# A change to a kernel

A Trainium2 kernel in Tile for eight cores. Each change is traced through the code before it is run; then its result is given, and at the end why.

## The reference

~~~python
import numpy as np
import jax
import jax.numpy as jnp
def _softmax(x, axis=-1):
    return jax.nn.softmax(x, axis=axis)
def _gelu(x):
    return jax.nn.gelu(x, approximate=True)
def _silu(x):
    return jax.nn.silu(x)
def _sigmoid(x):
    return jax.nn.sigmoid(x)
def _layernorm(x, axis=-1, eps=1e-05):
    m = jnp.mean(x, axis=axis, keepdims=True)
    v = jnp.var(x, axis=axis, keepdims=True)
    return (x - m) / jnp.sqrt(v + eps)
def _scatter_add(tgt, idx, src, axis=0):
    return tgt.at[idx].add(src)
def _segment_sum(src, seg, n):
    return jax.ops.segment_sum(src, seg, n)
kernel_name = 'mk_macaron_d1_jaxref_r4_55c593'
def setup_float32(seed: int=0):
    np.random.seed(seed)
    _w = jnp.asarray
    def _L0_attn_setup():
        import jax, jax.numpy as jnp
        import numpy as np
        B, L, D = (4, 512, 512)
        E, N, DT, DC = (1024, 16, 128, 4)
        EPS = 1e-05
        key = jax.random.key(0)
        ks = jax.random.split(key, 12)
        s = lambda k, shape, scale: jax.random.normal(k, shape, jnp.float32) * scale
        return {'x': jax.random.normal(ks[0], (B, L, D), jnp.float32), 'norm_w': jnp.ones((D,), jnp.float32), 'W_skip': s(ks[1], (E, D), 0.02), 'W_in': s(ks[2], (E, D), 0.02), 'conv_w': s(ks[3], (E, 1, DC), 0.1), 'conv_b': jnp.zeros((E,), jnp.float32), 'Wd1': s(ks[4], (DT, E), 0.02), 'Wd2': s(ks[5], (E, DT), 0.02), 'bd2': jnp.zeros((E,), jnp.float32), 'WB': s(ks[6], (N, E), 0.02), 'WC': s(ks[7], (N, E), 0.02), 'A_log': s(ks[8], (E, N), 0.5), 'W_D': jnp.ones((E,), jnp.float32), 'W_out': s(ks[9], (D, E), 0.02)}
    _L0_attn_in = _L0_attn_setup()
    def _L0_ffn_setup():
        import jax, jax.numpy as jnp
        import numpy as np
        def _sparsify_2to4(h):
            B, S, I = h.shape
            g = h.reshape(B, S, I // 4, 4)
            a = jnp.abs(g)
            _, idx = jax.lax.top_k(a, 2)
            pos = jnp.arange(4)
            mask = (pos == idx[..., 0:1]) | (pos == idx[..., 1:2])
            return (g * mask.astype(g.dtype)).reshape(B, S, I)
        key = jax.random.key(0)
        k1, k2, k3, k4 = jax.random.split(key, 4)
        B, S, H, I = (4, 512, 512, 2048)
        x = jax.random.normal(k1, (B, S, H), dtype=jnp.float32)
        w_gate = jax.random.normal(k2, (H, I), dtype=jnp.float32) / np.sqrt(H)
        w_up = jax.random.normal(k3, (H, I), dtype=jnp.float32) / np.sqrt(H)
        w_down = jax.random.normal(k4, (I, H), dtype=jnp.float32) / np.sqrt(I)
        return {'x': x, 'w_gate': w_gate, 'w_up': w_up, 'w_down': w_down}
    _L0_ffn_in = _L0_ffn_setup()
    _d = {'L0_attn_x': _L0_attn_in['x'], 'L0_attn_norm_w': _L0_attn_in['norm_w'], 'L0_attn_W_skip': _L0_attn_in['W_skip'], 'L0_attn_W_in': _L0_attn_in['W_in'], 'L0_attn_conv_w': _L0_attn_in['conv_w'], 'L0_attn_conv_b': _L0_attn_in['conv_b'], 'L0_attn_Wd1': _L0_attn_in['Wd1'], 'L0_attn_Wd2': _L0_attn_in['Wd2'], 'L0_attn_bd2': _L0_attn_in['bd2'], 'L0_attn_WB': _L0_attn_in['WB'], 'L0_attn_WC': _L0_attn_in['WC'], 'L0_attn_A_log': _L0_attn_in['A_log'], 'L0_attn_W_D': _L0_attn_in['W_D'], 'L0_attn_W_out': _L0_attn_in['W_out'], 'L0_ffn_w_gate': _L0_ffn_in['w_gate'], 'L0_ffn_w_up': _L0_ffn_in['w_up'], 'L0_ffn_w_down': _L0_ffn_in['w_down']}
    _x0 = _d['L0_attn_x']
    _d['L0_attn_x'] = jax.random.normal(jax.random.fold_in(jax.random.key(0), 1), (8, 512, 512), dtype=_x0.dtype)
    del _x0
    return _d
def reference_float32(L0_attn_x, L0_attn_norm_w, L0_attn_W_skip, L0_attn_W_in, L0_attn_conv_w, L0_attn_conv_b, L0_attn_Wd1, L0_attn_Wd2, L0_attn_bd2, L0_attn_WB, L0_attn_WC, L0_attn_A_log, L0_attn_W_D, L0_attn_W_out, L0_ffn_w_gate, L0_ffn_w_up, L0_ffn_w_down):
    def _L0_attn_ref(x, norm_w, W_skip, W_in, conv_w, conv_b, Wd1, Wd2, bd2, WB, WC, A_log, W_D, W_out):
        import jax, jax.numpy as jnp
        import numpy as np
        B, L, D = (4, 512, 512)
        E, N, DT, DC = (1024, 16, 128, 4)
        EPS = 1e-05
        xn = x * jax.lax.rsqrt(jnp.mean(x * x, axis=-1, keepdims=True) + EPS) * norm_w
        skip = xn @ W_skip.T
        u = xn @ W_in.T
        uc = jax.lax.conv_general_dilated(u.transpose(0, 2, 1), conv_w, (1,), [(DC - 1, 0)], dimension_numbers=('NCH', 'OIH', 'NCH'), feature_group_count=E)
        u = jax.nn.silu(uc.transpose(0, 2, 1) + conv_b)
        delta = jax.nn.softplus(u @ Wd1.T @ Wd2.T + bd2)
        Bt = u @ WB.T
        Ct = u @ WC.T
        A = -jnp.exp(A_log)
        def step(h, inps):
            d_l, b_l, c_l, u_l = inps
            h = jnp.exp(d_l[..., None] * A) * h + (d_l * u_l)[..., None] * b_l[:, None, :]
            y_l = jnp.einsum('ben,bn->be', h, c_l)
            return (h, y_l)
        h0 = jnp.zeros((x.shape[0], E, N), u.dtype)
        _, ys = jax.lax.scan(step, h0, (delta.transpose(1, 0, 2), Bt.transpose(1, 0, 2), Ct.transpose(1, 0, 2), u.transpose(1, 0, 2)))
        y = ys.transpose(1, 0, 2)
        y = (y + u * W_D) * jax.nn.silu(skip)
        return y @ W_out.T
    def _L0_ffn_ref(x, w_gate, w_up, w_down):
        import jax, jax.numpy as jnp
        import numpy as np
        def _sparsify_2to4(h):
            B, S, I = h.shape
            g = h.reshape(B, S, I // 4, 4)
            a = jnp.abs(g)
            _, idx = jax.lax.top_k(a, 2)
            pos = jnp.arange(4)
            mask = (pos == idx[..., 0:1]) | (pos == idx[..., 1:2])
            return (g * mask.astype(g.dtype)).reshape(B, S, I)
        h = jax.nn.silu(jnp.einsum('bsh,hi->bsi', x, w_gate)) * jnp.einsum('bsh,hi->bsi', x, w_up)
        h_sparse = _sparsify_2to4(h)
        return jnp.einsum('bsi,ih->bsh', h_sparse, w_down)
    x = L0_attn_x
    x = x + 0.5 * _L0_ffn_ref(_layernorm(x, axis=-1), L0_ffn_w_gate, L0_ffn_w_up, L0_ffn_w_down)
    x = x + _L0_attn_ref(_layernorm(x, axis=-1), L0_attn_norm_w, L0_attn_W_skip, L0_attn_W_in, L0_attn_conv_w, L0_attn_conv_b, L0_attn_Wd1, L0_attn_Wd2, L0_attn_bd2, L0_attn_WB, L0_attn_WC, L0_attn_A_log, L0_attn_W_D, L0_attn_W_out)
    x = x + 0.5 * _L0_ffn_ref(_layernorm(x, axis=-1), L0_ffn_w_gate, L0_ffn_w_up, L0_ffn_w_down)
    return x
_drawn_inputs = setup_float32
def setup_float32(seed=0):
    import zlib
    import numpy as np
    out = dict(_drawn_inputs(seed))
    spreads = {'L0_attn_norm_w': (1.0, 0.2),
     'L0_attn_conv_b': (0.0, 0.1),
     'L0_attn_bd2': (0.0, 0.1),
     'L0_attn_W_D': (1.0, 0.2)}
    factors = {}
    for name, (base, spread) in spreads.items():
        noise = np.random.default_rng([zlib.crc32(name.encode()), seed]).standard_normal(out[name].shape)
        drawn = base * np.exp(spread * noise) if base else spread * noise
        out[name] = jnp.asarray(drawn.astype(out[name].dtype))
    for name, factor in factors.items():
        out[name] = (out[name] * factor).astype(out[name].dtype)
    return out
def setup_inputs():
    return {k: jnp.asarray(v).astype(jnp.bfloat16) for k, v in setup_float32(0).items()}
def reference(**inputs):
    out = reference_float32(**{k: v.astype(jnp.float32) for k, v in inputs.items()})
    return jax.tree.map(lambda v: v.astype(jnp.bfloat16), out)
~~~

## The kernel

This version passes the check below. Parts that the changes do not touch are left out, as marked.

~~~python
import contextlib
import concourse.bass as bass
import concourse.tile as tile
from concourse import mybir
A = mybir.AluOpType
F = mybir.ActivationFunctionType
BF = mybir.dt.bfloat16
F32 = mybir.dt.float32
F16 = mybir.dt.float16
U16 = mybir.dt.uint16
ENG = mybir.EngineType
P = 128
L, D, I, E, N, DT = 512, 512, 2048, 1024, 16, 128
H = L // 2
ET = E // P
HS = 16.0
EPS = 1e-5
NG = 4
# ... lines 19 to 22 left out
def kernel(tc, ins, outs):
# ... lines 24 to 26 left out
    with (
        tc.sbuf_pool(name="const", bufs=1, reuse_waits="tile") as cp,
        tc.sbuf_pool(name="wts", bufs=1, reuse_waits="tile") as wp,
        tc.sbuf_pool(name="res", bufs=1, reuse_waits="tile") as rp,
        contextlib.ExitStack() as early,
        tc.psum_pool(name="psb", bufs=1) as pp,
        tc.tile_pool(name="scr", bufs=1, space=bass.MemoryType.DRAM) as dp,
        tc.manual_schedule(engines={ENG.PE, ENG.Activation, ENG.DVE, ENG.Pool}),
    ):
        ep0 = early.enter_context(tc.sbuf_pool(name="early0", bufs=1, side="right", reuse_waits="tile"))
# ... lines 37 to 48 left out
        ident = cp.tile([P, P], BF, name="ident")
# ... lines 50 to 60 left out
        wg = [wp.tile([P, 4, 512], BF, name=f"wg{g}") for g in range(4)]
        wu = [wp.tile([P, 4, 512], BF, name=f"wu{g}") for g in range(4)]
# ... lines 63 to 86 left out
        ep = early.enter_context(tc.sbuf_pool(name="early", bufs=1, side="right", reuse_waits="tile"))
# ... lines 88 to 98 left out
        for t in range(ET):
            cs = slice(t * P, (t + 1) * P)
# ... lines 101 to 116 left out
        def wide(i):
            return PT[f"w{i}"][:]
        def bank(i):
            return PT[i][:]
        def ln_stats(src, sp, m, eps):
# ... lines 122 to 125 left out
            nc.vector.bn_stats(st[:], src[:, m, :])
            nc.vector.bn_aggr(mv[:], st[:])
            nc.gpsimd.tensor_scalar(ve[:], mv[:, 1:2], eps, None, A.add)
            nc.gpsimd.tensor_tensor(r[:], ve[:], mhalf[:], op=A.pow)
            return mv, r
        def ln_apply(src, dst, m, mvr):
            mv, r = mvr
            nc.vector.tensor_scalar(dst[:, m, :], src[:, m, :], mv[:, 0:1], r[:], A.subtract, A.mult)
        def pe_transpose(xln, b, m, strided):
            pt = bank(b).bitcast(BF)[:, 0 : 4 * P].rearrange("p (k c) -> p k c", k=4)
            for k in range(4):
                src = xln[:, m, k::4] if strided else xln[:, m, k * P : (k + 1) * P]
                nc.tensor.transpose(pt[:, k, :], src, ident[:])
            return pt
        def evac(pt, xT, m):
            nc.vector.tensor_copy(xT[:, :, m * P : (m + 1) * P], pt)
        rot = [0]
        def gu_mm(xT, g, c0, w, o=0):
            pts = []
            for w_ in (wg, wu):
                i = rot[0] % 3
                rot[0] += 1
                pt = wide(i)[:, :, o : o + w]
                for kk in range(4):
                    for k in range(4):
                        nc.tensor.matmul(
                            pt[:, kk, :], w_[g][:, k, kk::4],
                            xT[:, k, c0 : c0 + w], start=k == 0, stop=k == 3, skip_group_check=True,
                        )
                pts.append(pt)
            return pts
        def gu_post(fp, pts, hs, g, c0, w, fast):
            pg, pu = pts
            def tl(name, n, dt):
                return fp.tile([P, n, H], dt, name=name, tag=name, bufs=2)[:, :, 0:w]
            s = tl("s", 4, BF)
            nc.scalar.activation(s, pg, F.Silu)
            uv = tl("uv", 4, F16)
            nc.scalar.activation(uv, pu, F.Copy, scale=1.0 / HS)
            h = tl("h", 4, F16)
            nc.vector.tensor_tensor(h, uv, s, op=A.mult)
            key = tl("key", 4, U16)
            for kk in range(4):
                nc.vector.tensor_scalar(
                    key[:, kk, :], h[:, kk, :].bitcast(U16), 0x7FFC, 3 - kk, A.bitwise_and, A.bitwise_or
                )
            mx = tl("mx", 2, U16)
            mn = tl("mn", 2, U16)
            nc.vector.tensor_tensor(mx, key[:, 0:2, :], key[:, 2:4, :], op=A.max)
            nc.vector.tensor_tensor(mn, key[:, 0:2, :], key[:, 2:4, :], op=A.min)
            ta = tl("ta", 1, U16)
            tb = tl("tb", 1, U16)
            nc.vector.tensor_tensor(ta, mx[:, 0:1, :], mx[:, 1:2, :], op=A.min)
            nc.vector.tensor_tensor(tb, mn[:, 0:1, :], mn[:, 1:2, :], op=A.max)
            nc.vector.tensor_tensor(ta, ta, tb, op=A.max)
            mask = tl("mask", 4, F16)
            nc.vector.tensor_tensor(mask, key, ta.to_broadcast([P, 4, w]), op=A.is_ge)
            (nc.vector if fast else nc.gpsimd).tensor_tensor(hs[g][:, :, c0 : c0 + w], h, mask, op=A.mult)
        def gu(fp, xT, hs, g, c0, w, fast=False):
            gu_post(fp, gu_mm(xT, g, c0, w), hs, g, c0, w, fast)
        def down_mm(wd, hs, m, b, gs):
            po = bank(b)
            for g in gs:
                for kk in range(4):
                    nc.tensor.matmul(
                        po, hs[g][:, kk, m * P : (m + 1) * P], wd[:, g, kk, :],
                        start=g == 0 and kk == 0, stop=g == 3 and kk == 3, skip_group_check=True,
                    )
            return po
        ALL = range(4)
        f1ps = contextlib.ExitStack()
        with tc.sbuf_pool(name="f1", bufs=1, reuse_waits="tile") as fp:
            p6 = f1ps.enter_context(tc.psum_pool(name="psf1", bufs=1, reuse_waits="tile"))
            wides(p6, "f", 3)
            for i in range(14):
                nc.tensor.matmul(bank(6), warm[:, 0:P], warm[:], start=True, stop=True)
            xln = fp.tile([P, 4, D], BF, name="xln")
            xT = fp.tile([P, 4, L], BF, name="xT")
            hs = [fp.tile([P, 4, L], F16, name=f"hs{g}") for g in range(4)]
            def ln_half(hf):
                ms = (2 * hf, 2 * hf + 1)
                mvs = [ln_stats(x_sb, fp, m, EPS) for m in ms]
                for m, mvr in zip(ms, mvs):
                    ln_apply(x_sb, xln, m, mvr)
            def tr_half(hf):
                for m in (2 * hf, 2 * hf + 1):
                    evac(pe_transpose(xln, 6 + (m + 1) % 2, m, True), xT, m)
            ln_half(0)
            tr_half(0)
            pts0 = gu_mm(xT, 0, 0, H)
            ln_half(1)
            tr_half(1)
            nc.vector.tensor_scalar(negA[:], negA[:], -1.0, -1e-22, A.mult, A.min)
            def mk_dgc(t):
                nc.gpsimd.tensor_tensor(
                    dgc[:, t], ident[:].unsqueeze(1).to_broadcast([P, 4, P]),
                    praw["convw"][1][:, t, :].unsqueeze(2).to_broadcast([P, 4, P]), op=A.mult,
                )
            for g in ALL:
                pts = gu_mm(xT, g, 0, H) if g else pts0
                if g == 2:
                    for t, raw in praw.values():
                        nc.gpsimd.tensor_copy(t[:], raw[:])
                    nc.gpsimd.tensor_scalar(normw[:], normw[:], (1.0 + EPS) ** -0.5, None, A.mult)
# ... lines 230 to 232 left out
                gu_post(fp, pts, hs, g, 0, H, False)
            for g in ALL:
                pts = gu_mm(xT, g, H, H)
# ... lines 236 to 238 left out
                for W in (WinT, WskT):
                    nc.vector.tensor_scalar(W[:, g, :], W[:, g, :], normw[:, g : g + 1], None, A.mult)
                gu_post(fp, pts, hs, g, H, H, g == 3)
            xln2 = fp.tile([P, 4, D], BF, name="xln2")
            E2 = EPS * EPS / (1.0 + EPS)
            def evac_x1(m, po):
                nc.vector.scalar_tensor_tensor(x1[:, m, :], po, 0.5 * HS, x_sb[:, m, :], A.mult, A.add)
            po = [None] * 4
            po[0] = down_mm(wd, hs, 0, 6, ALL)
            evac_x1(0, po[0])
            mv0 = ln_stats(x1, fp, 0, E2)
            po[1] = down_mm(wd, hs, 1, 7, ALL)
            ln_apply(x1, xln2, 0, mv0)
            evac_x1(1, po[1])
            mv1 = ln_stats(x1, fp, 1, E2)
            f1ps.close()
            p6 = f1ps.enter_context(tc.psum_pool(name="psm1", bufs=1, reuse_waits="tile"))
            banks(p6, "m", range(6))
            def proj(t, cs):
                for k in range(4):
                    nc.tensor.matmul(
                        bank(2 + t % 4)[:, cs], WinT[:, k, t * P : (t + 1) * P], xT2[:, k, cs],
                        start=k == 0, stop=k == 3, skip_group_check=True,
                    )
            po[2] = down_mm(wd, hs, 2, 0, ALL)
            ln_apply(x1, xln2, 1, mv1)
            evac(pe_transpose(xln2, 6, 0, False), xT2, 0)
            evac_x1(2, po[2])
            mv2 = ln_stats(x1, fp, 2, E2)
            evac(pe_transpose(xln2, 7, 1, False), xT2, 1)
            ln_apply(x1, xln2, 2, mv2)
            down_mm(wd, hs, 3, 1, range(3))
            evac(pe_transpose(xln2, 6, 2, False), xT2, 2)
            po[3] = down_mm(wd, hs, 3, 1, [3])
            evac_x1(3, po[3])
            mv3 = ln_stats(x1, fp, 3, E2)
            ln_apply(x1, xln2, 3, mv3)
            for t in range(4):
                proj(t, slice(0, 3 * P))
            evac(pe_transpose(xln2, 7, 3, False), xT2, 3)
            for t in range(4):
                proj(t, slice(3 * P, L))
            nc.gpsimd.tensor_tensor(
                dgD[:], ident[:].unsqueeze(1).to_broadcast([P, ET, P]),
                praw["wD"][1][:].unsqueeze(2).to_broadcast([P, ET, P]), op=A.mult,
            )
        with tc.sbuf_pool(name="mam", bufs=1, reuse_waits="tile") as mp:
# ... lines 286 to 298 stand in the diff
            C2 = mp.tile([N, H], BF, name="C2")
            cbs = mp.tile([N, H], BF, name="cbs")
# ... lines 301 to 327 stand in the diff
            with tc.sbuf_pool(name="m1", bufs=1, reuse_waits="tile") as sp:
                p1 = bank(0)
                pBC = bank(1)[0 : 2 * N, :]
                ups = {}
                def conv(t):
                    up = ups[t]
                    last = t == ET - 1
                    pc = bank(6 + t % 2).rearrange("p (a k) -> p a k", a=2)
                    taps = [(0, 2, 1, 1), (0, 0, 1, 0), (1, 2, 0, 2), (1, 0, 0, 1)]
                    if last:
                        for c in (3, 1):
                            nc.tensor.matmul(
                                pc, dgc[:, t, c, :], up[:, :, (c + 1) // 2 : (c + 1) // 2 + H],
                                start=c == 3, stop=False, skip_group_check=True,
                            )
                    for i, (oh, c, ih, off) in enumerate(taps):
                        nc.tensor.matmul(
                            pc[:, oh, :], dgc[:, t, c, :], up[:, ih, off : off + H],
                            start=i == 0 and not last, stop=i == len(taps) - 1, skip_group_check=True,
                        )
                    src = pc
                    if not last:
                        src = sp.tile([P, 2, H], F32, name="cu", tag="cu", bufs=2)[:]
                        nc.vector.scalar_tensor_tensor(src, up[:, :, 2:], convw[:, t, 3:4], pc, A.mult, A.add)
                        nc.vector.scalar_tensor_tensor(src, up[:, :, 1 : 1 + H], convw[:, t, 1:2], src, A.mult, A.add)
                    nc.scalar.activation(
                        u[:, t, :].rearrange("p (a k) -> p a k", a=2), src, F.Silu, bias=convb[:, t : t + 1]
                    )
                def acc(t):
                    st, sp_ = t == 0, t == ET - 1
                    nc.tensor.matmul(p1, Wd1T[:, t, :], u[:, t, :], start=st, stop=sp_, skip_group_check=True)
                    nc.tensor.matmul(pBC, WBCT[:, t, :], u[:, t, :], start=st, stop=sp_, skip_group_check=True)
                for t in range(ET + 3):
                    if t < ET:
                        b = 2 + t % 4
                        if t >= 4:
                            proj(t, slice(0, L))
                        up = sp.tile([P, 2, H + 2], BF, name="up", tag="up", bufs=4)
                        ups[t] = up
                        nc.gpsimd.memset(up[:, :, 0:2], 0.0)
                        nc.scalar.copy(up[:, :, 2:], bank(b).rearrange("p (a k) -> p a k", a=2))
                    if 0 <= t - 1 < ET:
                        conv(t - 1)
                    if 0 <= t - 3 < ET:
                        acc(t - 3)
                BC = sp.tile([2 * N, L], BF, name="BC")
                d1 = sp.tile([P, L], BF, name="d1")
                nc.scalar.activation(tiny[:, 2:3], tiny[:, 0:1], F.Softplus)
                nc.vector.tensor_copy(d1[:], p1)
                nc.vector.tensor_copy(BC[:], pBC)
# ... lines 378 to 394 stand in the diff
                    t, k = i // 4, i % 4
                    nc.tensor.matmul(
                        bank(2 + t % 4), WskT[:, k, t * P : (t + 1) * P], xT2[:, k, :],
                        start=k == 0, stop=k == 3, skip_group_check=True,
                    )
                    if k == 3 and t < 6:
                        s_gt(t)
                def dview(t):
                    flat = dl[:, t].rearrange("p a s -> p (a s)")
                    return flat[:, 0 : 2 * (S + 1)].rearrange("p (a s) -> p a s", s=S + 1)[:, :, 0:H]
                def delta(t):
                    pd = bank(6 + t % 2)
                    nc.tensor.matmul(pd, Wd2T[:, t * P : (t + 1) * P], d1[:], start=True, stop=True, skip_group_check=True)
                    nc.scalar.activation(
                        dview(t), pd.rearrange("p (a k) -> p a k", a=2), F.Softplus, bias=bd2[:, t : t + 1]
                    )
                def dsum(t):
                    nc.gpsimd.tensor_tensor(dl[:, t, 2, 2 : H + 1], dl[:, t, 0, 1:H], dl[:, t, 1, 2 : H + 1], op=A.add)
                def dmul(t):
                    nc.vector.tensor_tensor(
                        du[:, t, :].rearrange("p (a k) -> p a k", a=2), dview(t),
                        u[:, t, :].rearrange("p (a k) -> p a k", a=2), op=A.mult,
                    )
                def skips(n):
                    pos[0] = min(4 * ET, pos[0] + n)
                    for i in range(pos[0] - n, pos[0]):
                        skip_mm(i)
                pos = [0]
                skips(3)
# ... lines 424 to 448 stand in the diff
                skips(2)
                nc.tensor.matmul(bank(1)[:, 0:H], ones16[:], cbs[:], start=True, stop=True, skip_group_check=True)
                nc.vector.tensor_copy(cbb[:], bank(1)[:, 0:H])
                for lb in range(2):
                    mk_dgB(lb, NG)
                skips(4)
                dmul(6)
                dmul(7)
                skips(4 * ET - pos[0])
                for t in range(6, ET):
                    s_gt(t)
            f1ps.close()
            early.close()
            with (
                tc.sbuf_pool(name="m3z", bufs=1, side="right", reuse_waits="tile") as zp,
                tc.sbuf_pool(name="m3", bufs=1, side="right", reuse_waits="tile") as sp,
            ):
                pyps = contextlib.ExitStack()
                pyp = pyps.enter_context(tc.psum_pool(name="pspy", bufs=1, reuse_waits="tile"))
                banks(pyp, "y", range(2))
                pbps = contextlib.ExitStack()
# ... lines 470 to 504 stand in the diff
                    nc.tensor.matmul(py[:, 0:H], ident[:], vt[t][:], start=False, stop=False, skip_group_check=True)
                def s_q(g):
                    t, n0 = g // GPT, (g % GPT) * NG
                    q = qt[g] = sp.tile([P, NG, H], BF, name="q", tag="q", bufs=2)
                    nc.vector.tensor_tensor(q[:], at[g][:, 1], bet[g][:], op=A.mult)
                def s_pb(g):
                    t, n0 = g // GPT, (g % GPT) * NG
                    q = qt[g]
                    pb = pbt_[g] = wide(g % 2)
# ... lines 514 to 520 stand in the diff
                        nc.tensor.matmul(pb[:, j : j + 2, :], ident[:], q[:, j : j + 2, :], start=False, stop=True, skip_group_check=True)
# ... lines 522 to 564 stand in the diff
                OB = (6, 7, 4, 5)
                def outproj(m, ts):
                    for t in ts:
                        nc.tensor.matmul(
                            bank(OB[m]), gt[:, t, m * P : (m + 1) * P], WoT[:, t, :],
                            start=t == 0, stop=t == ET - 1, skip_group_check=True,
# ... lines 571 to 628 stand in the diff
                outproj(0, [ET - 2])
                outproj(1, [ET - 2])
                outproj(2, range(2))
                outproj(0, [ET - 1])
                outproj(1, [ET - 1])
                outproj(2, range(2, ET))
                outproj(3, range(ET))
        with (
            tc.sbuf_pool(name="gath", bufs=1, reuse_waits="tile") as gp,
            tc.sbuf_pool(name="f2", bufs=1, reuse_waits="tile") as fp,
        ):
            mine = gp.tile([P, 4, D], BF, name="mine")
            pieces = [(0, 0, D), (1, 0, D), (2, 0, D), (3, 0, D // 2), (3, D // 2, D)]
            every = [gp.tile([P, 8, c1 - c0], BF, name=f"every{j}") for j, (m, c0, c1) in enumerate(pieces)]
            wd2 = fp.tile([P, 4, 4, D], BF, name="wd2")
            for g in range(4):
                nc.sync.dma_start(out=wd2[:, g, :, :], in_=wdr[g])
            xln = fp.tile([P, 4, D], BF, name="xlnb")
            xT = fp.tile([P, 4, L], BF, name="xTb")
            hs = [fp.tile([P, 4, L], F16, name=f"hsb{g}") for g in range(4)]
            mvs = {}
            def x1_add(m):
                nc.vector.scalar_tensor_tensor(x1[:, m, :], bank(OB[m]), 0.5, x1[:, m, :], A.mult, A.add)
            x1_add(0)
            mvs[0] = ln_stats(x1, fp, 0, EPS)
            x1_add(1)
            mvs[1] = ln_stats(x1, fp, 1, EPS)
            ln_apply(x1, xln, 0, mvs[0])
            evac(pe_transpose(xln, 6, 0, True), xT, 0)
            ln_apply(x1, xln, 1, mvs[1])
# ... lines 659 to 661 left out
            f2ps = contextlib.ExitStack()
            wides(f2ps.enter_context(tc.psum_pool(name="psf2", bufs=1, reuse_waits="tile")), "g", 3)
            rot[0] = 0
            with tc.collective(replica_groups=[list(range(8))], shared_outs=[e[:] for e in every], sems=5) as cc:
                orr = out.rearrange("r (m p two) d -> two m p r d", two=2, p=P)
                def finish(m, po):
                    for j, (m_, c0, c1) in enumerate(pieces):
                        if m_ != m:
                            continue
                        nc.vector.scalar_tensor_tensor(
                            mine[:, m, c0:c1], po[:, c0:c1], 0.5 * HS, x1[:, m, c0:c1], A.mult, A.add
                        )
                        inc = cc.remote_dma_broadcast_einops(
                            every[j][:], mine[:, m, c0:c1], remote_sem=cc.sems[j], repeat="R p f -> S p R f"
# ... lines 676 to 693 stand in the diff
                        finish(g - 2, down_mm(wd2, hs, g - 2, 6 + g % 2, ALL))
                for g in ALL:
                    pts = gu_mm(xT, g, H + P, P)
                    if g == 3:
                        finish(2, po)
                    gu_post(fp, pts, hs, g, H + P, P, True)
                    if g == 2:
                        po = down_mm(wd2, hs, 2, 6, ALL)
                down_mm(wd2, hs, 3, 7, range(3))
                finish(3, down_mm(wd2, hs, 3, 7, [3]))
            f2ps.close()
~~~

## The check

Each version is built for the chip and then run in the instruction-level simulator with its race detector on. The run must end, and the outputs must be finite and agree with the reference within bounds. A version can fail by a data race, a semaphore race, a deadlock, NaN or inf, wrong values, a read of memory that it has not written, or a refusal by the build. The simulator fills memory that was never written with NaN and refuses most reads of bytes that still belong to an earlier tile. Tile gives a tile its slot at its first write; tiles of one tag take their slots in the order in which the code first writes them, while other ready work may be reordered; a deadlock over slots is found when the kernel is built. The race detector takes semaphore waits and drains, with what follows from them, as order. Queue order serves between TensorE's matmuls and transposes, except in the row-tile case below; on another engine it does not order a compute instruction's write after an earlier compute instruction's read, whatever the distance. It also counts as data races, when nothing orders them, two engines on one PSUM bank and 32-partition quadrant, reads included; two matmuls from different row tiles of one tiling mode into one bank and quadrant; and two Pool instructions in which different Q7 cores both read or both write the same 16 partitions, the cores being counted from each operand's start partition. A wait on an engine's compute instruction covers its earlier compute instructions. Most reads of SBUF or PSUM bytes last written under another tensor's name are refused, padding included.

## Change 1, to the kernel above

~~~diff
--- before.py
+++ after.py
@@ -286,13 +286,13 @@
             u = mp.tile([P, ET, L], BF, name="u")
             gt = mp.tile([P, ET, L], BF, name="gt")
             dgB = mp.tile([P, 2, N, P], BF, name="dgB")
-            dgE = mp.tile([P, 2, N // 2, P], BF, name="dgE")
-            Bbc = mp.tile([P, N // 2, H], BF, name="Bbc")
-            Cbc = mp.tile([P, N, 2, H], BF, name="Cbc")
+            dgC = mp.tile([P, N, 2, 2, P], BF, name="dgC")
+            Bbc = mp.tile([P, N, H], BF, name="Bbc")
+            Cbc = mp.tile([P, NG, 2, H], BF, name="Cbc")
             cbb = mp.tile([P, H], BF, name="cbb")
             dl = mp.tile([P, ET, 3, S], BF, name="dl")
             du = mp.tile([P, ET, L], BF, name="du")
-            bt = mp.tile([P, 4, N], F32, name="bt")
+            bt = mp.tile([P, 6, 2 * N], F32, name="bt")
             nc.gpsimd.memset(dl[:, :, 0, H:], 0.0)
             nc.gpsimd.memset(dl[:, :, 2, 1:2], RESET)
             dut, vt = {}, {}
@@ -301,27 +301,30 @@
             def mk_dgB(lb, n0):
                 for n in range(n0, n0 + NG):
                     nc.vector.tensor_scalar(dgB[:, lb, n, :], ident[:], bt[:, 2 + lb, n : n + 1], None, A.mult)
+            def pool_diag(dst, src):
+                nc.gpsimd.tensor_tensor(
+                    dst, ident[:].unsqueeze(1).to_broadcast([P, NG, P]),
+                    src.unsqueeze(2).to_broadcast([P, NG, P]), op=A.mult,
+                )
             def pool_dgB(c):
                 for lb in range(2):
-                    nc.gpsimd.tensor_tensor(
-                        dgB[:, lb, c * NG : (c + 1) * NG, :], ident[:].unsqueeze(1).to_broadcast([P, NG, P]),
-                        bt[:, 2 + lb, c * NG : (c + 1) * NG].unsqueeze(2).to_broadcast([P, NG, P]), op=A.mult,
-                    )
-            def mk_dgE(c):
-                for lb in range(2):
-                    nc.gpsimd.tensor_tensor(
-                        dgE[:, lb, c * NG : (c + 1) * NG, :], ident[:].unsqueeze(1).to_broadcast([P, NG, P]),
-                        bt[:, lb, (2 * c + 1) * NG : (2 * c + 2) * NG].unsqueeze(2).to_broadcast([P, NG, P]), op=A.mult,
-                    )
-            def s_tr(t, b):
-                ptr = bank(b).bitcast(BF)[:, 0:L].rearrange("p (a k) -> p a k", a=4)
-                for lb in range(4):
-                    nc.tensor.transpose(ptr[:, lb, :], du[:, t, lb * P : (lb + 1) * P], ident[:])
-                dut[t] = mp.tile([P, 4, P], BF, name="duT", tag="duT", bufs=2)
-                if t:
-                    nc.scalar.copy(dut[t][:], ptr)
-                else:
-                    nc.vector.tensor_copy(dut[t][:], ptr)
+                    pool_diag(dgB[:, lb, c * NG : (c + 1) * NG, :], bt[:, 2 + lb, c * NG : (c + 1) * NG])
+            def cval(a_, lb):
+                return bt[:, (2 if a_ else 4) + lb, N:]
+            def pool_dgC(c):
+                for a_ in range(2):
+                    for lb in range(2):
+                        pool_diag(dgC[:, c * NG : (c + 1) * NG, a_, lb, :], cval(a_, lb)[:, c * NG : (c + 1) * NG])
+            def mk_dgC(c):
+                for n in range(c * NG, (c + 1) * NG):
+                    for a_ in range(2):
+                        for lb in range(2):
+                            nc.vector.tensor_scalar(
+                                dgC[:, n, a_, lb, :], ident[:], cval(a_, lb)[:, n : n + 1], None, A.mult
+                            )
+            def s_tr(t):
+                dut[t] = mp.tile([P, 2, P], BF, name="duT", tag="duT", bufs=3)
+                nc.sync.dma_start_transpose(out=dut[t][:], in_=du[:, t, H:])
             def s_v(t):
                 vt[t] = mp.tile([P, H], BF, name="v", tag="v", bufs=2)
                 nc.gpsimd.tensor_tensor(vt[t][:], du[:, t, 0:H], cbb[:], op=A.mult)
@@ -378,17 +381,16 @@
                 scr = dp.tile([2 * N, L], BF, name="scr")
                 nc.sync.dma_start(out=scr[:], in_=BC[:])
                 nc.sync.dma_start(out=C2[:], in_=scr[N:, 0:H])
-                for n0 in (0, 2 * NG):
+                for n0 in range(0, N, NG):
                     nc.sync.dma_start(
-                        out=Bbc[:, n0 // 2 : n0 // 2 + NG, :],
+                        out=Bbc[:, n0 : n0 + NG, :],
                         in_=scr[n0 : n0 + NG, 0:H].unsqueeze(0).to_broadcast([P, NG, H]),
                     )
-                for n0 in range(0, N, NG):
-                    for a_, c0 in ((1, H), (0, 1)):
-                        nc.sync.dma_start(
-                            out=Cbc[:, n0 : n0 + NG, a_, :],
-                            in_=scr[N + n0 : N + n0 + NG, c0 : c0 + H].unsqueeze(0).to_broadcast([P, NG, H]),
-                        )
+                for a_, c0 in ((1, H), (0, 1)):
+                    nc.sync.dma_start(
+                        out=Cbc[:, :, a_, :],
+                        in_=scr[2 * N - NG :, c0 : c0 + H].unsqueeze(0).to_broadcast([P, NG, H]),
+                    )
                 def s_gt(t):
                     nc.vector.tensor_copy(gt[:, t, :], bank(2 + t % 4))
                 def skip_mm(i):
@@ -424,25 +426,23 @@
                 for t in range(ET):
                     delta(t)
                     if t == 0:
-                        ptb = bank(1).bitcast(BF)[:, 0 : 4 * N].rearrange("p (a n) -> p a n", a=4)
-                        for lb in range(4):
-                            nc.tensor.transpose(ptb[:, lb, :], BC[0:N, lb * P : (lb + 1) * P], ident[0:N, 0:N])
+                        ptb = bank(1).bitcast(BF)[:, 0 : 12 * N].rearrange("p (a n) -> p a n", a=6)
+                        for lb in range(6):
+                            c0 = lb * P if lb < 4 else 1 + (lb - 4) * P
+                            nc.tensor.transpose(ptb[:, lb, :], BC[:, c0 : c0 + P], ident[0 : 2 * N, 0 : 2 * N])
                         nc.vector.tensor_copy(bt[:], ptb)
                         dsum(0)
-                        mk_dgE(0)
+                        pool_dgC(0)
                         dmul(0)
+                        s_tr(0)
                     skips(2 if t < 2 else 1)
                     if t == 1:
                         for lb in range(2):
                             mk_dgB(lb, 0)
-                    if t == 2:
-                        s_tr(0, 0)
                     if t == 4:
                         nc.vector.tensor_tensor(cbs[:], BC[0:N, 0:H], C2[:], op=A.mult)
                     if 1 <= t < 4:
                         dmul(t)
-                    if t in (1, 2):
-                        dsum(t)
                 skips(2)
                 dmul(4)
                 dmul(5)
@@ -470,35 +470,19 @@
                 wides(pbps.enter_context(tc.psum_pool(name="pspb", bufs=1, reuse_waits="tile")), "p", 2)
                 GPT = N // NG
                 G = ET * GPT
-                at, bet, qt, pbt_, ht, wt, zt, pyt, tht = ({} for _ in range(9))
+                at, bet, qt, pbt_, hwt, hTt, pyt, tht = ({} for _ in range(8))
                 def s_exp(g):
                     t, n0 = g // GPT, (g % GPT) * NG
                     a = at[g] = sp.tile([P, 3, NG, H], F16, name="a", tag="a", bufs=4)
                     for j in range(NG):
                         nc.scalar.activation(a[:, :, j, :], dl[:, t, :, 1 : H + 1], F.Exp, scale=negA[:, t, n0 + j : n0 + j + 1])
-                def be_pool(g):
+                def s_be(g):
                     t, ng = g // GPT, g % GPT
-                    return ng == 0 or ng == 2
-                def s_be(g, part):
-                    t, ng = g // GPT, g % GPT
-                    if part == 0:
-                        bet[g] = sp.tile([P, NG, H], BF, name="be", tag="be", bufs=5)
-                    b = bet[g]
-                    if be_pool(g):
-                        if part == 0:
-                            nc.gpsimd.tensor_tensor(
-                                b[:], Bbc[:, ng // 2 * NG : (ng // 2 + 1) * NG, :],
-                                du[:, t, 0:H].unsqueeze(1).to_broadcast([P, NG, H]), op=A.mult,
-                            )
-                        return
-                    pe_ = bank(6 + part).rearrange("p (n k) -> p n k", n=2)
-                    c0 = ng // 2 * NG + 2 * part
-                    for lb in range(2):
-                        nc.tensor.matmul(
-                            pe_[:, :, lb * P : (lb + 1) * P], dut[t][:, lb, :], dgE[:, lb, c0 : c0 + 2, :],
-                            start=lb == 0, stop=True, skip_group_check=True,
-                        )
-                    nc.scalar.copy(b[:, 2 * part : 2 * part + 2, :], pe_)
+                    b = bet[g] = sp.tile([P, NG, H], BF, name="be", tag="be", bufs=4)
+                    nc.gpsimd.tensor_tensor(
+                        b[:], Bbc[:, ng * NG : (ng + 1) * NG, :],
+                        du[:, t, 0:H].unsqueeze(1).to_broadcast([P, NG, H]), op=A.mult,
+                    )
                 def s_py(t):
                     py = pyt[t] = bank(t % 2)
                     nc.tensor.matmul(py, dgD[:, t, :], u[:, t, :], start=True, stop=False, skip_group_check=True)
@@ -514,7 +498,7 @@
                     for j in range(0, NG, 2):
                         for lb in range(2):
                             nc.tensor.matmul(
-                                pb[:, j : j + 2, lb * P : (lb + 1) * P], dut[t][:, 2 + lb, :],
+                                pb[:, j : j + 2, lb * P : (lb + 1) * P], dut[t][:, lb, :],
                                 dgB[:, lb, n0 + j : n0 + j + 2, :], start=lb == 0, stop=False, skip_group_check=True,
                             )
                     for j in range(0, NG, 2):
@@ -522,43 +506,57 @@
                 def s_scan(g):
                     t, n0 = g // GPT, (g % GPT) * NG
                     a = at[g]
-                    h = ht[g] = zp.tile([P, NG, H], BF, name="h", tag="hh", bufs=4)
+                    hw = hwt[g] = zp.tile([P, 2, NG, H], BF, name="hw", tag="hw", bufs=4)
                     nc.vector.tensor_tensor_scan(
-                        h[:].rearrange("p n k -> p (n k)"), a[:, 2].rearrange("p n k -> p (n k)"),
+                        hw[:, 1].rearrange("p n k -> p (n k)"), a[:, 2].rearrange("p n k -> p (n k)"),
                         pbt_[g].rearrange("p n k -> p (n k)"), 0.0, A.mult, A.add,
                     )
                     if g <= QS - 1:
                         s_q(g + 1)
                     if g >= QS - 1 and ok(g + 2):
                         s_q(g + 2)
-                    w = wt[g] = zp.tile([P, NG, H], BF, name="w", tag="w", bufs=4)
-                    z = zt[g] = zp.tile([P, NG, 2, H], BF, name="z", tag="z", bufs=5)
-                    nc.vector.tensor_tensor(w[:], a[:, 0], h[:], op=A.mult)
-                    if not zo_pool(g):
-                        s_zo(g, nc.vector)
-                    if g == G - 1:
-                        s_ze(g, nc.vector)
-                def zo_pool(g):
-                    return g < G - 2 and (g % 4 == 1 or g % 8 == 7)
-                def s_zo(g, eng):
-                    t, n0 = g // GPT, (g % GPT) * NG
-                    eng.tensor_tensor(zt[g][:, :, 1, :], ht[g][:], Cbc[:, n0 : n0 + NG, 1, :], op=A.mult)
-                def s_ze(g, eng):
-                    t, n0 = g // GPT, (g % GPT) * NG
-                    eng.tensor_tensor(zt[g][:, :, 0, :], wt[g][:], Cbc[:, n0 : n0 + NG, 0, :], op=A.mult)
+                    if not w_pool(g):
+                        s_w(g, nc.vector)
+                def w_pool(g):
+                    return 8 <= g < G - 1 and g % 2 == 0
+                def s_w(g, eng):
+                    eng.tensor_tensor(hwt[g][:, 0], at[g][:, 0], hwt[g][:, 1], op=A.mult)
+                    hT = hTt[g] = zp.tile([P, 2, NG, 2, P], BF, name="hT", tag="hT", bufs=5)
+                    if g < GZ:
+                        nc.sync.dma_start_transpose(
+                            out=hT[:].rearrange("p a n b e -> p (a n b) e"), in_=hwt[g][:].rearrange("p a n k -> p (a n k)")
+                        )
+                    else:
+                        for a_ in (1, 0):
+                            nc.vector.tensor_tensor(
+                                hT[:, a_].rearrange("p n b e -> p n (b e)"), hwt[g][:, a_], Cbc[:, :, a_, :], op=A.mult
+                            )
                 def s_acc(g):
                     t, n0 = g // GPT, (g % GPT) * NG
-                    py, z = pyt[t], zt[g]
-                    for j in range(NG):
-                        last = n0 + j == N - 1
-                        nc.tensor.matmul(py[:, 1:H], ident[:], z[:, j, 0, 0 : H - 1], start=False, stop=False, skip_group_check=True)
-                        nc.tensor.matmul(py[:, H:], ident[:], z[:, j, 1, :], start=False, stop=last, skip_group_check=True)
+                    py, hT = pyt[t], hTt[g]
+                    for a_ in (1, 0):
+                        for j in range(NG):
+                            last = n0 + j == N - 1 and a_ == 0
+                            if g >= GZ:
+                                z = hT[:, a_, j].rearrange("p b e -> p (b e)")
+                                c0, w = (H, H) if a_ else (1, H - 1)
+                                nc.tensor.matmul(
+                                    py[:, c0 : c0 + w], ident[:], z[:, 0:w], start=False, stop=last, skip_group_check=True
+                                )
+                                continue
+                            for lb in range(2):
+                                c0 = H + lb * P if a_ else 1 + lb * P
+                                w = P - 1 if not a_ and lb else P
+                                nc.tensor.matmul(
+                                    py[:, c0 : c0 + w], hT[:, a_, j, lb, :], dgC[:, n0 + j, a_, lb, 0:w],
+                                    start=False, stop=last and lb == 1, skip_group_check=True,
+                                )
                 def s_tanh(t):
                     th = tht[t] = sp.tile([P, L], BF, name="th", tag="th", bufs=2)
                     nc.scalar.activation(th[:], gt[:, t, :], F.Tanh, scale=0.5)
                 def s_out(t):
-                    for hf in range(2):
-                        cs = slice(hf * H, (hf + 1) * H)
+                    for hf in range(2) if t == ET - 1 else range(1):
+                        cs = slice(hf * H, (hf + 1) * H) if t == ET - 1 else slice(0, L)
                         th = tht[t][:, cs]
                         nc.vector.scalar_tensor_tensor(th, th, 1.0, pyt[t][:, cs], A.add, A.mult)
                         nc.vector.tensor_tensor(gt[:, t, cs], th, gt[:, t, cs], op=A.mult)
@@ -571,58 +569,68 @@
                         )
                 def ok(g):
                     return 0 <= g < G
-                LAG = 3
+                LAG = 4
                 QS = 6
+                GZ = G - 1
+                accd = [0]
+                def accs(upto):
+                    while accd[0] <= upto:
+                        g = accd[0]
+                        s_acc(g)
+                        if g % GPT == GPT - 1:
+                            outs_due.append(g // GPT)
+                        accd[0] += 1
+                outs_due = []
                 for i in range(-3, G):
                     if ok(i + 3):
                         s_exp(i + 3)
                     if i == -3:
-                        s_be(0, 0)
-                        s_be(2, 0)
+                        s_be(0)
+                        s_be(1)
                         s_v(0)
-                        mk_dgE(1)
-                    elif i == -2:
-                        s_be(1, 0)
-                        s_be(1, 1)
+                        pool_dgB(2)
+                        dsum(1)
+                        s_be(2)
                     elif i == -1:
                         s_q(0)
                         s_pb(0)
-                        s_be(3, 0)
-                        s_be(3, 1)
-                    elif i > 0 and ok(i + 3):
-                        s_be(i + 3, 0)
+                        s_tr(1)
+                    elif i >= 0 and ok(i + 3):
+                        s_be(i + 3)
                     if i >= QS and ok(i + 1):
                         s_pb(i + 1)
-                    if ok(i - 1):
-                        s_ze(i - 1, nc.gpsimd)
-                        if zo_pool(i - 1):
-                            s_zo(i - 1, nc.gpsimd)
-                    if i > 0 and ok(i + 3):
-                        s_be(i + 3, 1)
+                    if ok(i - 1) and w_pool(i - 1):
+                        s_w(i - 1, nc.gpsimd)
                     if ok(i):
                         s_scan(i)
-                        if i < 2:
-                            pool_dgB(i + 2)
-                        if i < 5:
-                            dsum(i + 3)
+                        if i == 0:
+                            for lb in range(2):
+                                mk_dgB(lb, 3 * NG)
+                            pool_dgC(1)
+                        if i < 6:
+                            dsum(i + 2)
+                        if 1 <= i < 3:
+                            mk_dgC(i + 1)
                         if i < QS:
                             s_pb(i + 1)
                         if i % GPT == GPT - 2:
                             s_tanh(i // GPT)
-                    if ok(i + 4) and i + 4 > 0 and (i + 4) % GPT == 0:
-                        s_tr((i + 4) // GPT, 6)
+                    if i > 0 and ok(i + 4) and (i + 4) % GPT == 0:
+                        s_tr((i + 4) // GPT)
                     if ok(i + 2) and i + 2 > 0 and (i + 2) % GPT == 0:
                         s_v((i + 2) // GPT)
-                    if ok(i - LAG):
-                        s_acc(i - LAG)
-                    if ok(i - LAG - 1) and (i - LAG - 1) % GPT == GPT - 1:
-                        s_out((i - LAG - 1) // GPT)
+                    due, outs_due[:] = list(outs_due), []
+                    for t in due:
+                        s_out(t)
+                    accs(i - LAG + max(0, min(2, i - G + 3)))
                     if i >= 0 and i % GPT == 1:
                         s_py(i // GPT)
                     if G - 3 <= i <= G - 2:
                         outproj(i - G + 3, range(ET - 2))
-                for g in range(G - LAG, G):
-                    s_acc(g)
+                for t in outs_due:
+                    s_out(t)
+                outs_due[:] = []
+                accs(G - 1)
                 s_out(ET - 1)
                 pbps.close()
                 banks(pyps.enter_context(tc.psum_pool(name="pspo", bufs=1, reuse_waits="tile")), "o", range(2, 6))
@@ -676,18 +684,32 @@
                         )
                         cc.wait_inc(cc.sems[j], inc, acquire=[every[j][:]])
                         nc.sync.dma_start(out=orr[m // 2, m % 2][:, :, c0:c1], in_=every[j][:])
-                gu_mm(xT, 0, 0, P)
-                evac(pe_transpose(xln, 7, 1, True), xT, 1)
-                rot[0] = 0
-                gu_mm(xT, 0, P, P, P)
-                pts = [wide(0), wide(1)]
+                def gate_up(g, w_, i, c0, w, o):
+                    pt = wide(i)[:, :, o : o + w]
+                    for kk in range(4):
+                        for k in range(4):
+                            nc.tensor.matmul(
+                                pt[:, kk, :], w_[g][:, k, kk::4], xT[:, k, c0 : c0 + w],
+                                start=k == 0, stop=k == 3, skip_group_check=True,
+                            )
+                gate_up(0, wg, 0, 0, P, 0)
+                nc.scalar.copy(xT[:, :, P : 2 * P], pe_transpose(xln, 7, 1, True))
+                gate_up(0, wu, 1, 0, P, 0)
+                gate_up(0, wg, 0, P, P, P)
+                gate_up(0, wu, 1, P, P, P)
+                pts0 = [wide(0), wide(1)]
                 for m in range(2, 4):
                     mvs[m] = ln_stats(x1, fp, m, EPS)
                 for m in range(2, 4):
                     ln_apply(x1, xln, m, mvs[m])
-                    evac(pe_transpose(xln, 4 + m, m, True), xT, m)
+                gate_up(1, wg, 2, 0, H, 0)
+                evac(pe_transpose(xln, 6, 2, True), xT, 2)
+                gate_up(1, wu, 0, 0, H, 0)
+                evac(pe_transpose(xln, 7, 3, True), xT, 3)
+                pts1 = [wide(2), wide(0)]
+                rot[0] = 1
                 for g in ALL:
-                    gu_post(fp, pts if g == 0 else gu_mm(xT, g, 0, H), hs, g, 0, H, False)
+                    gu_post(fp, (pts0, pts1)[g] if g < 2 else gu_mm(xT, g, 0, H), hs, g, 0, H, False)
                 for g in ALL:
                     gu(fp, xT, hs, g, H, P, fast=True)
                     if g >= 2:
~~~

### Trace

1. Hunks in order.
- 286: `dgE` goes; `dgC` [P,16,2,2,P] bf16 is new; `Bbc` grows to N rows; `Cbc` shrinks to NG rows; `bt` becomes [P,6,32] fp32.
- 301: new `pool_diag`, `cval`, `pool_dgC`, `mk_dgC`; `s_tr` becomes a DMA transpose of `du[:, t, H:]` into tag `duT`, bufs=3.
- 378: `Bbc` is loaded for all 16 states, `Cbc` from `scr` rows 28 to 31.
- 424: six transposes of `BC` into bank 1; `pool_dgC(0)`, `s_tr(0)`; `dsum(1)`, `dsum(2)` move.
- 470: `s_be` is Pool only, tag `be` bufs=4.
- 514: `dut` index `lb`.
- 522: tag `hw` merges h and w; `s_w` fills tag `hT` (bufs=5); `s_acc` multiplies by `dgC`; `s_out` takes full width for t<7.
- 571: LAG=4, GZ=31, `accs`, `outs_due`, moved builders.
- 676: second FFN; `gate_up` writes `wide(0)`, `wide(1)`, `wide(2)`; `xT` block 1 is copied on ScalarE; `rot[0] = 1`.

2. SBUF per partition. In `mam`: `dgC` adds 16384 B, `dgE` frees 4096 B, `Bbc` adds 4096 B, `Cbc` drops from 16384 to 4096 B, `bt` adds 512 B, `duT` drops from 2048 to 1536 B; net +4096 B. In `m3z`: old 8192+8192+20480 = 36864 B, new 4×4096+5×4096 = 36864 B. `be` frees 2048 B. The allocations needed for a total are left out.

3. `bt` and `dgC`. `ptb` is 12×16 = 192 bf16 columns as [6,32]. Each transpose takes `BC[:, c0 : c0 + P]`, 32×128, to 128×32, in even aligned runs. Starts are 0, 128, 256, 384, 1, 129; the last ends at column 256, inside L. `cval(1, lb)` reads blocks 2, 3 (C at columns H onward), matching `Cbc[..., 1, :]` with c0=H. `cval(0, lb)` reads blocks 4, 5 (columns 1 to 256), matching c0=1. `dgB` still reads columns n<16 of blocks 2, 3, which are B.

4. Are builders written before first use? `dgB` chunks 0 and 1 come in m1, chunk 2 at i=-3, chunk 3 at i=0; `s_pb(3)` is at i=2. `dgC` chunk 0 in m1, 1 at i=0, 2 at i=1, 3 at i=2; `s_acc(0)` is at i=4. `dsum(1)` at i=-3, `dsum(2..7)` at i=0..5; `s_exp(4)` is at i=1, `s_exp(8)` at i=5, `s_exp(28)` at i=25. All precede their readers. `Cbc` holds C states 12 to 15, used only by g=31, whose n0 is 12.

5. DMA transposes. Sources are bf16 with 128 partitions, destinations are SBUF, and every one is issued from `nc.sync`. The Trainium skill, "DMA: Bandwidth & Descriptors", warns that two transposing streams in flight corrupt each other; SP alone is one stream. It also warns about remote writes beside transposes; the last one, `s_w(30)`, feeds `s_acc(30)`, upstream of `finish`. `hT` as (a n b) e is 16 blocks of 128 against 2048 source columns. How the builder treats a 3-D output it does not say.

6. `s_tr` and `duT`. `s_tr(0)` follows `dmul(0)`, `s_tr(1)` is at i=-1, `s_tr(t)` at i=4t-4 for t=2..7. `s_pb(4t)` is at i=4t-1. `dut[3]` at i=8 reuses the slot of `dut[0]`, last read by `s_pb(3)` at i=2. That closes.

7. Ring slots. `be`: 0, 1, 2 at i=-3, then i+3 from i=0; `s_be(4)` at i=1 needs `s_q(0)`, done at i=-1. `a` (4 slots): `s_exp(i+3)` reuses the slot of `at[i-1]`. For g=8, `s_w(8, nc.gpsimd)` comes in trip i=9 after `s_exp(12)`. It needs `s_scan(8)` and an `hT` slot, and the Pool instruction before it, `s_be(12)`, needs only `s_q(8)` from trip 6. No cycle; the passing `w` multiply was earlier, so this only stalls ScalarE. `hT`: g=8 is allocated in trip 9 before g=9, so five slots need `s_acc(3)` and `s_acc(4)`, issued in trips 7 and 8.

8. `accs` at the tail, G=32. i=29 gives 25, i=30 gives 27, i=31 gives 29; then `accs(31)`. `s_acc(27)` queues t=6, emitted at i=31. `outproj(0, range(6))` at i=29 needs `s_out(5)`: `s_acc(23)` at i=27, emitted at i=28. `s_py(t)` at i=4t+1 follows `s_out(t-2)` at i=4t in the same bank. `hT[31]` needs `s_acc(26)`, issued at i=30. In `s_acc`, lhsT is [k,e], rhs is diagonal in k; for a_=0, lb=1 it writes columns 129 to 255 with w=127. All accumulate with `start=False` onto the `start=True` of `s_py`. The arithmetic matches the old form.

9. Second FFN, writes to `wide(0)` in program order. `gate_up(0, wg, 0, 0, P, 0)` and `gate_up(0, wg, 0, P, P, P)` fill it with the gate of group 0 for columns 0 to 255. Later `start=True` matmuls clear bits only, after each group of four has ended, so the data stands. `pts0 = [wide(0), wide(1)]` records access patterns, not values.

10. Is `wide(0)` read before its next write? `gate_up(1, wu, 0, 0, H, 0)` has i=0, o=0, w=H: it writes `wide(0)[:, :, 0:256]`, every kk, with `start=k == 0`. Between the two writes stand `gate_up(0, wu, 1, P, P, P)`, `ln_stats`, `ln_apply`, `gate_up(1, wg, 2, ...)` and one `evac` of a `pe_transpose`; none reads `wide(0)`. The first reader, `nc.scalar.activation(s, pg, F.Silu)` in `gu_post` for g=0, is traced afterwards, in the loop. The Trainium skill, "PSUM — Partial Sum Buffer", states that matmuls start and complete in program order, so the up projection of group 1 replaces the gate of group 0. The ScalarE read is then ordered after that last write as an ordinary dependency, so nothing races.

11. Consequence. For g=0, `s` is silu of `wu[1]` output and `uv` is the up of group 0; `hs[0][:, :, 0:256]` is finite and wrong, as is its mask. Group 1 gets `[wide(2), wide(0)]`, which is right. With `rot[0] = 1`, g=2 uses wides 1, 2 and g=3 uses 0, 1, each traced after its readers. One quarter of the hidden units is wrong for token blocks m=0, 1, which enter `down_mm(wd2, hs, g - 2, ...)` and the output with weight 0.5.

12. Remaining places. `nc.scalar.copy` reads bank 7 as bf16 into SBUF, which is legal, and precedes the readers of `xT` block 1. Transposes for m=2, 3 stay in banks 6, 7. `s_out` at full width writes `gt[:, t, :]` after `s_tanh(t)` read it through `th`.

13. Weighing. The overwrite of `wide(0)` in step 10 is certain on every schedule and rests on printed lines. A refusal for space or for the transpose shape would come earlier but is only possible: growth is 4096 B and the total cannot be formed. The forecast is a run that ends with finite outputs, wrong in half of the tokens of every batch.

Verdict before the run: it gives wrong values (chance of passing: 3 in 100).

### Result

The version gave wrong values.

~~~text
AssertionError: relative error 1.186556e-01 > 2e-2
assert 0.11865557687158956 < 0.02
~~~

## Trying a fix

Step 10 found it: `gate_up(1, wu, 0, 0, H, 0)` replaces group 0's gate, and step 11's wrong quarter gives the relative error 1.186556e-01 against 2e-2. Group 0's `gu_post` must be traced first; all eight PSUM banks are taken, so another wide tile is no option.

~~~diff
--- before.py
+++ after.py
@@ -705,10 +705,11 @@
                 gate_up(1, wg, 2, 0, H, 0)
                 evac(pe_transpose(xln, 6, 2, True), xT, 2)
+                gu_post(fp, pts0, hs, 0, 0, H, False)
                 gate_up(1, wu, 0, 0, H, 0)
                 evac(pe_transpose(xln, 7, 3, True), xT, 3)
                 pts1 = [wide(2), wide(0)]
                 rot[0] = 1
-                for g in ALL:
-                    gu_post(fp, (pts0, pts1)[g] if g < 2 else gu_mm(xT, g, 0, H), hs, g, 0, H, False)
+                for g in range(1, 4):
+                    gu_post(fp, pts1 if g == 1 else gu_mm(xT, g, 0, H), hs, g, 0, H, False)
                 for g in ALL:
                     gu(fp, xT, hs, g, H, P, fast=True)
~~~

The Silu read of `wide(0)` now precedes its rewrite, which then waits for it. `gu_post` needs only finished matmuls and two-slot scratch tags, so no wait cycle arises, and no tile is added. Groups 2 and 3 still take wides 1, 2 and 0, 1 after their readers. The old error fits one wrong quarter in half of the tokens. The remaining risk is a race or small value fault that the first message hid. Chance of passing: 90 in 100.

The patched version passed the check.

The run confirms the cause and shows no second fault behind it; the patched version was not run on a chip. The patch cures the fault. It gives up an overlap: `gate_up(1, wu, 0, 0, H, 0)` and the block-3 transposes behind it now wait for the Silu. "must be traced first" is too wide: only the Silu read of `wide(0)` has to precede. "all eight PSUM banks are taken" rests partly on the left-out `wides`.

## Why change 1 failed

The deciding rule is Tile's: dependencies follow trace order, and a saved access pattern is not a read, so within one tile a read holds back a write over its bytes only if it is traced before that write. Before the change, each `gu_mm` that wrote over an earlier group's columns of a wide was traced after the `gu_post` that read them. A chip would compute the same wrong values: the Trainium skill, "PSUM — Partial Sum Buffer", states that matmul writes land in issue order.

The trace in hindsight. Step 10 decided it, and it holds. The counts of step 7 hold: `hT[8]` and `hT[9]` take the slots freed by `s_acc(3)` and `s_acc(4)` in trips 7 and 8, and with QS=6 `s_q(8)` is issued in trip 6. Step 2 rested on left-out allocations and step 5 on unknown builder handling of a 3-D transpose output; the run built, which settles both for the builder. The patched version keeps the mamba hunks unchanged.

To carry over. When matmuls into a rotating PSUM region are hoisted ahead of the code that evacuates it, list the writes and reads of each region in trace order and check that every read of a result stands before the next write over its bytes. Saved access patterns name addresses, not values.
